# A change to a kernel

A Trainium2 kernel in raw Bass. Each change is traced through the code before it is run; then its result is given, and at the end why.

## The inputs

From the reference program:

~~~python
kernel_name = 'mk_adj_resnorm_d2_adj_r2_55b89d'
~~~

The reference program's inputs, by name, type and shape:

~~~text
x: float32 [8, 1024, 384]
adj: float32 [8, 1024, 1024]
L0_gnn_wq: float32 [384, 384]
L0_gnn_bq: float32 [384]
L0_gnn_wk: float32 [384, 384]
L0_gnn_bk: float32 [384]
L0_gnn_wv: float32 [384, 384]
L0_gnn_bv: float32 [384]
L0_gnn_wo: float32 [384, 384]
L0_gnn_bo: float32 [384]
L0_gnn_w1: float32 [384, 1536]
L0_gnn_b1: float32 [1536]
L0_gnn_w2: float32 [1536, 384]
L0_gnn_b2: float32 [384]
L0_gnn_alpha1: float32 [384]
L0_gnn_gamma1: float32 [384]
L0_gnn_alpha2: float32 [384]
L0_gnn_gamma2: float32 [384]
L1_gnn_Wq: float32 [384, 384]
L1_gnn_bq: float32 [384]
L1_gnn_Wk: float32 [384, 384]
L1_gnn_bk: float32 [384]
L1_gnn_Wv: float32 [384, 384]
L1_gnn_bv: float32 [384]
L1_gnn_beta: float32 []
~~~

## The kernel

This version passes the check below. Parts that the changes do not touch are left out, as marked.

~~~python
from contextlib import ExitStack
import concourse.bass as bass
from concourse import mybir
F32 = mybir.dt.float32
F32R = mybir.dt.float32r
ALU = mybir.AluOpType
ACT = mybir.ActivationFunctionType
P = 128
B, N, D = 8, 1024, 384
FF = 1536
QT = N // P
KT = D // P
CH = 512
NC = N // CH
TPC = CH // P
FT = FF // P
HEADS = (8, 12)
HD = (D // HEADS[0], D // HEADS[1])
GROUP = (2, 4)
VCOL = (64, 32)
RMS_EPS, LN_EPS = 1e-6, 1e-5
MASKED = -9e15
BIG = 3.0e38
STEPS = [QT * h for h in HEADS]
STEP0 = [0, STEPS[0]]
NSTEP = sum(STEPS)
GROUPS = [STEPS[l] // GROUP[l] for l in (0, 1)]
GROUP0 = [0, GROUPS[0]]
NGROUP = sum(GROUPS)
QK = 2 * KT
UNITS = ([("x", k, 0) for k in range(KT)] + [("qk", u, 0) for u in range(2)] + [("v", t, 0) for t in range(TPC - 1)]
         + [("x", k, 1) for k in range(KT)] + [("v", TPC - 1, 0)] + [("qk", u, 1) for u in range(2)]
         + [unit for j in range(QT - TPC) for unit in (("qk", 2 + j, 0), ("qk", 2 + j, 1), ("v", TPC + j, 1))])
PROJ = len(UNITS)
SPLIT = PROJ - QT
TR = 2 * NC * KT
HU = NC * FT
LAST = 4
YS = HU - LAST - 1
ROOTS = 4 * QT
AHEAD = 3
TS = AHEAD + 1
PV_PARTS = (1, 2)
PTS = 8
AS = 2
ADJ_USES = QT // AS
STAT_LAG, LN_LAG = 1, 3
def done(kind, i, c):
    return UNITS.index((kind, i, c)) + 1
def bank_of(l, n):
    return ((7, 4, 5, 6, 0, 1, 2, 3) if l == 1 else (2, 3, 0, 1, 4, 5, 6, 7))[n % 8]
def head_pieces(layer, m):
    hd, out, d = HD[layer], [], m * P
    while d < (m + 1) * P:
        n = min(hd - d % hd, (m + 1) * P - d)
        out.append((d - m * P, d // hd, d % hd, n))
        d += n
    return out
def head_tile(layer, h):
    return ((h + 1) * HD[layer] - 1) // P
def stack_copies(layer, is_k, h):
    if layer == 0:
        half = 64 * (h % 2)
        return [(0, 2, half), (1, 3, half)] if is_k else [(0, 0, half), (1, 1, half)]
    return [(0, 1, 0), (0, 1, 32), (1, 1, 64)] if is_k else [(0, 0, 0), (1, 0, 32), (0, 0, 64)]
def stack_col(layer, blk, h):
    return (blk * HEADS[0] // 2 + h // 2) * N if layer == 0 else (blk * HEADS[1] + h) * N
HELPED = (5, 12)
def stack_dmas(layer, m, is_k):
    out = []
    for row, h, off, n in head_pieces(layer, m):
        for part, blk, at in stack_copies(layer, is_k, h):
            queue = int((len(out) + 1) * HELPED[0] // HELPED[1] > len(out) * HELPED[0] // HELPED[1])
            out.append((row, n, part, blk, h, at + off, queue))
    return out
def stack_sem(layer, m, is_k):
    return 2 if (layer, m, is_k) == (1, KT - 1, 1) else is_k
def staged(layer, m, s, queue):
    tiles = [(l, i) for l in range(layer + 1) for i in range(KT if l < layer else m + 1)]
    return 16 * sum(d[-1] == queue for l, i in tiles for w in range(2) if stack_sem(l, i, w) == s
                    for d in stack_dmas(l, i, w))
def gnn_kernel(nc, x, adj, wq0, bq0, wk0, bk0, wv0, bv0, wo, bo, w1, b1, w2, b2, al1, ga1, al2, ga2,
               wq1, bq1, wk1, bk1, wv1, bv1, beta, out):
    with ExitStack() as ctx:
        def sb(name, shape, dt=F32, at=ctx):
            return at.enter_context(nc.sbuf_tensor(name, shape, dt))
        def sem(name):
            return ctx.enter_context(nc.semaphore(name))
        def dram(name, shape):
            return nc.dram_tensor(name, shape, F32, kind="Internal").ap()
# ... lines 91 to 94 left out
        X = sb("X", [P, QT, D])
        O = sb("O", [P, QT, D])
        V = sb("V", [P, QT, D])
# ... lines 98 to 103 left out
        betac, powc, epsr, epsl = (small[:, 4 * KT + FT + i:4 * KT + FT + i + 1] for i in range(4))
        ident = sb("ident", [P, P])
        nmax = sb("nmax", [P, QT, HEADS[1]])
        rsum = sb("rsum", [P, QT, HEADS[1]])
        OT = sb("OT", [P, 2, P])
        stat = sb("stat", [P, QT, 13])
        arena = sb("arena", [P, 24 * N], F32R)
        proj = ExitStack()
        stg = sb("stg", [P, 2, 2, N], F32R, proj)
        xT = sb("xT", [P, 2, KT, N], F32R, proj)
        wv = sb("wv", [P, 2, KT, D], F32R, proj)
        wqk = sb("wqk", [P, 4, 2 * KT * P], F32R, proj)
        proj.close()
        attn = ExitStack()
        PT = sb("PT", [P, PTS, QT, P], at=attn)
        T = sb("T", [P, TS, N], at=attn)
        sb("below_wqk", [P, P + P], at=attn)
        maskt = sb("maskt", [P, N], at=attn)
        A = sb("A", [P, AS, N], at=attn)
# ... lines 123 to 131 left out
        ps = ctx.enter_context(nc.psum_tensor("ps", [P, 8, CH], F32))
        def f32(ap):
            return ap.bitcast(F32)
# ... lines 135 to 149 left out
        proj_hi = sem("proj_hi")
        proj_done = sem("proj_done")
        stacked = [[sem(f"stacked_{w}_{e}") for w in ("q", "k", "last")] for e in ("sync", "gpsimd")]
        adj_in = [sem(f"adj_in{i}") for i in range(AS)]
        mask_step = sem("mask_step")
        mask_ready = sem("mask_ready")
# ... lines 156 to 176 left out
        dve_step = sem("dve_step")
# ... lines 178 to 196 left out
        def rows(w):
            return w.rearrange("(k p) n -> p k n", p=P)
        PIECES = []
# ... lines 200 to 209 left out
        NP_ = len(PIECES)
        PW = 2 * KT * D
        def split_view(i, part):
            s = arena[:, (i % 3) * PW:(i % 3 + 1) * PW]
            kind = PIECES[i][3]
            if kind == "cols":
                return s.rearrange("p (m h k c) -> p h k m c", m=KT, h=2, k=KT)[:, part]
            if kind == "rows":
                return s.rearrange("p (h k n) -> p h k n", h=2, k=KT)[:, part]
            return s.rearrange("p (f h n) -> p h f n", f=KT, h=2)[:, part]
        def raw_view(i):
            v = raw[i % 3]
            if PIECES[i][3] == "cols":
                return v.rearrange("p (k m c) -> p k m c", k=KT, m=KT)
            return v.rearrange("p (k n) -> p k n", k=KT)
        def all_split(q):
            return 16 * sum(piece_outs(j) for j in range(q, NP_, 3))
        def piece_outs(i):
            return len(PIECES[i][2])
        def outs_before(i):
            return sum(piece_outs(j) for j in range(i % 3, i + 1, 3))
        def stack(block, h):
            c = stack_col(1, block, h)
            return arena[0:96, c:c + N]
        def half_rows(block, h):
            r, c = 64 * (h % 2), stack_col(0, block, h)
            return arena[r:r + HD[0], c:c + N]
        def v_cols(layer, h):
            return slice(h * HD[layer], (h + 1) * HD[layer])
        def last_of_group(layer, s):
            return s < STEPS[layer] and s % GROUP[layer] == GROUP[layer] - 1
        def wait_alone(eng, sem_, value):
            eng.wait_ge(sem_, value)
            eng.sem_inc(waits_passed, 1)
        def first_weights(sp, l):
            for u in range(4):
                sp.dma_start(f32(wqk[:, u, :]), d_qk[l, u // 2, u % 2]).then_inc(wqk_in[u], 16)
            sp.dma_start(f32(wv[:]).rearrange("p h k n -> p (h k n)"), d_v[l]).then_inc(wv_in, 16)
        def store_and_next(sp, b, t):
            sp.wait_ge(x_free, b * QT + t + 1)
            nb = (b + 1) % B
            sp.dma_start(X[:, t, :], x[nb, t * P:(t + 1) * P, :]).then_inc(x_in[t], 16)
            sp.wait_ge(out_ready, b * QT + t + 1)
            sp.dma_start(out[b, t * P:(t + 1) * P, :], O[:, t, :]).then_inc(out_done[t], 16)
        def copy_stacks(eng, b, l, u, mine):
            m, is_k = u // 2, u % 2
            wait_alone(eng, proj_done, b * 2 * PROJ + l * PROJ + done("qk", u, 1))
            for row, n, part, blk, h, at, queue in stack_dmas(l, m, is_k):
                if queue == mine:
                    dst = arena[at:at + n, stack_col(l, blk, h):stack_col(l, blk, h) + N]
                    eng.dma_start(f32(dst), f32(staging(l, u, part)[row:row + n, :])
                                  ).then_inc(stacked[queue][stack_sem(l, m, is_k)], 16)
        def wait_stacks(eng, b, l, m, is_k):
            for s in (is_k,) if stack_sem(l, m, is_k) == is_k else (is_k, 2):
                for queue in range(2):
                    eng.wait_ge(stacked[queue][s], b * staged(1, KT - 1, s, queue) + staged(l, m, s, queue))
        def o_space(i):
            return O[:].rearrange("p t n -> p (t n)")[:, i * N:(i + 1) * N]
        def staging(l, u, part):
            if (l, u) != (1, QK - 1):
                return stg[:, u % 2, part, :]
            return wqk[:, 2:4, :].rearrange("p i n -> p (i n)")[:, 0:N] if part else o_space(0).bitcast(F32R)
        def adj_rows(l, t):
            return o_space(1) if l == 1 and t == 0 else A[:, (t + 1) % AS, :]
        def pt_slot(i):
            return (i + PTS // 2) % PTS
        def acts_b(l, i):
            return (i % 4 == 1 or i % 12 == 7) if l == 1 else i % 2 == 1
        def t_bank(i, part):
            return 4 + (2 * i + part) % 3
        def evacs_b(l, i, by):
            return sum(acts_b(l, j) == by for j in range(i))
        def wait_evac_b(eng, b, l, i, by):
            count = sum(evacs_b(l_, STEPS[l_], by) for l_ in (0, 1))
            eng.wait_ge(pt_evacB[by], b * count + l * evacs_b(0, STEPS[0], by) + evacs_b(l, i, by))
        def copied_at(l, i):
            G = GROUP[l]
            return i // G - 1 if G < i < STEPS[l] + G and i % G == G - 1 else None
        def scaled_at(l, i):
            return copied_at(l, i - 1)
        def rms(link, b, idx, t, gain):
            nc.vector.wait_ge(rms_ready, b * 2 * QT + idx + 1)
            link(nc.vector.scalar_tensor_tensor(out=O[:, t, :], in0=O[:, t, :], scalar=stat[:, t, 2:3], in1=gain,
                                                op0=ALU.mult, op1=ALU.mult))
        def layer_stats(b, src, idx, t):
            nc.vector.bn_stats(stat[:, t, 4:10], src).then_inc(stats_step, 1)
            wait_alone(nc.vector, stats_step, b * 2 * QT + idx + 1)
            nc.vector.bn_aggr(stat[:, t, 10:12], stat[:, t, 4:10]).then_inc(var_ready, 1)
        def layer_norm(b, src, dst, idx, t):
            nc.vector.wait_ge(ln_ready, b * 2 * QT + idx + 1)
            return nc.vector.tensor_scalar(dst, src, stat[:, t, 10:11], stat[:, t, 12:13], ALU.subtract, ALU.mult)
        def inverse_root(pool, b, n, src, eps, dst):
            nc.gpsimd.tensor_tensor(src, src, eps, ALU.add).then_inc(root_step, 1)
            pool.wait_ge(root_step, b * ROOTS + n)
            return nc.gpsimd.tensor_tensor(dst, src, powc, ALU.pow)
        def lo_tr(dve, b, k):
            c, kt = k % (NC * KT) // KT, k % KT
            dve.wait_ge(tr_hi, b * TR + k + 1)
            dve.tensor_tensor(xT1[:, c, 1, kt, :], ps[:, tr_bank(k), :], f32(xT1[:, c, 0, kt, :]), ALU.subtract
                              ).then_inc(tr_lo, 1)
        def tail_sum(dve, b, t):
            dve.wait_ge(pre2_ready, b * QT + t + 1)
            dve.wait_ge(y_rows, b * QT + t + 1)
            dve.tensor_tensor(O[:, t, :], ps[:, t % TPC, 0:D], O[:, t, :], ALU.add).then_inc(res_ready, 1)
        def tail_norms(dve, b, link, t):
            rms(link, b, QT + t, t, al2_b)
            dve.wait_ge(pool_step, b * QT + t + 1)
            link(dve.tensor_tensor(O[:, t, :], O[:, t, :], X[:, t, :], ALU.add))
            layer_stats(b, O[:, t, :], t, t)
        def tail_end(dve, b, t):
            layer_norm(b, O[:, t, :], X[:, t, :], t, t).then_inc(x_ready, 1)
        def lo_unit(dve, b, l, n):
            kind, i, c = UNITS[n]
            src, sl = ps[:, bank_of(l, n), :], slice(c * CH, (c + 1) * CH)
            if kind == "v":
                dve.wait_ge(proj_ready, b * 2 * PROJ + l * PROJ + n + 1)
                dve.tensor_tensor(V[:, i, :], src[:, 0:D], bvb[:, l, :], ALU.add).then_inc(proj_done, 1)
                return
            splits = sum(kind_ != "v" for kind_, _, _ in UNITS[0:n + 1])
            dve.wait_ge(proj_hi, b * 2 * SPLIT + l * SPLIT + splits)
            if kind == "x":
                dve.tensor_tensor(xT[:, 1, i, sl], src, f32(xT[:, 0, i, sl]), ALU.subtract).then_inc(proj_done, 1)
            else:
                m, is_k = i // 2, i % 2
                dve.scalar_tensor_tensor(
                    out=staging(l, i, 1)[:, sl], in0=src, scalar=bqk[:, l % 2, is_k, m:m + 1],
                    in1=f32(staging(l, i, 0)[:, sl]), op0=ALU.add, op1=ALU.subtract).then_inc(proj_done, 1)
        def feed_forward(b, link):
            dve = nc.vector
            for k in range(KT, NC * KT):
                lo_tr(dve, b, k)
            def x1(t):
                rms(link, b, t, t, al1_b)
                dve.tensor_tensor(O[:, t, :], O[:, t, :], ga1_b, ALU.add).then_inc(x1_ready, 1)
            for t in range(QT):
                dve.wait_ge(pre1_ready, b * QT + t + 1)
                dve.wait_ge(ao_ready, b * QT + t + 1)
                dve.tensor_tensor(O[:, t, :], ps[:, ao_bank(t), 0:D], O[:, t, :], ALU.add).then_inc(res_ready, 1)
                if t >= 2:
                    x1(t - 2)
# ... lines 350 to 377 left out
        def tr_bank(k):
            if k < NC * KT:
                return k
            return (7, 0, 1)[k % KT] if k < NC * KT + KT else 7
        def ao_bank(t):
            return (6 + t) % 8
        def out_stats(b, t):
            nc.vector.wait_ge(x_free, b * QT + t + 1)
            layer_stats(b, O[:, t, :], QT + t, t)
        def transposed_unit(pe, k):
            c, kt = k % (NC * KT) // KT, k % KT
            for j in range(TPC):
                mm = pe.transpose(ps[:, tr_bank(k), j * P:(j + 1) * P], O[:, c * TPC + j, kt * P:(kt + 1) * P], ident[:])
            mm.then_inc(tr_ready, 1)
        block = ctx.enter_context(nc.Block())
        @block.sync
        def _(sp):
            for t in range(QT):
                sp.dma_start(X[:, t, :], x[0, t * P:(t + 1) * P, :]).then_inc(x_in[t], 16)
            for i in range(NP_ + 2):
# ... lines 398 to 402 left out
                if j >= 0:
                    sp.wait_ge(w_lo, j + 1)
                    s = arena[:, (j % 3) * PW:(j % 3 + 1) * PW].rearrange("p (d n) -> p d n", d=piece_outs(j))
                    for d, dst in enumerate(PIECES[j][2]):
                        sp.dma_start(dst, f32(s[:, d, :])).then_inc(split_out[j % 3], 16)
                if j == NP_ - 4:
                    for q in range(3):
# ... lines 410 to 413 left out
            with nc.Fori(0, B, engines=[sp.engine], hint_back_edge=True) as b:
                for l in (0, 1):
                    if l == 1:
                        sp.wait_ge(ao_ready, b * QT + QT)
                        first_weights(sp, l)
                        sp.wait_ge(x_ready, b * QT + QT)
                        sp.dma_start(adj_rows(l, 0), adj[b, 0:P, :]).then_inc(adj_in[0], 16)
                    for u in range(QK):
                        copy_stacks(sp, b, l, u, 0)
                        if u + 4 < QK:
                            sp.wait_ge(proj_ready, b * 2 * PROJ + l * PROJ + done("qk", u, 1))
                            sp.dma_start(f32(wqk[:, u, :]), d_qk[l, (u + 4) // 2, u % 2]).then_inc(wqk_in[u], 16)
                        if u == 3 and l == 0:
                            sp.dma_start(adj_rows(l, 0), adj[b, 0:P, :]).then_inc(adj_in[0], 16)
                    if l == 1:
                        wait_stacks(sp, b, l, KT - 1, 1)
                    for t in range(1, QT):
                        if t >= AS:
                            sp.wait_ge(sum_ready, b * NSTEP + STEP0[l] + (t - AS + 1) * HEADS[l])
                        sp.dma_start(adj_rows(l, t), adj[b, t * P:(t + 1) * P, :]).then_inc(adj_in[t % AS], 16)
                        if l == 1 and t >= 3:
                            store_and_next(sp, b, t - 3)
                    if l == 0:
# ... lines 437 to 439 left out
                        for f in range(FT):
                            w = 2 * half
                            sp.dma_start(f32(arena[:, f * w:(f + 1) * w]), d_ff[f]).then_inc(ff_in[f], 16)
                    else:
                        store_and_next(sp, b, QT - 3)
# ... lines 445 to 451 left out
            for i in range(4):
                sp.wait_ge(wqk_in[i], 16 * (2 * B * (2 if i < 2 else 1) + 1))
            sp.wait_ge(wv_in, 16 * (2 * B + 1))
            for t in range(QT):
                sp.wait_ge(x_in[t], 16 * (B + 1))
        @block.gpsimd
        def _(pool):
            nc.gpsimd.memset(ident[:], 0.0).then_inc(ident_zero, 1)
            pool.wait_ge(ident_zero, 1)
            nc.gpsimd.affine_select(out=ident[:], in_=ident[:], compare_op=ALU.not_equal, fill=1.0, base=0,
# ... lines 462 to 474 left out
            pool.wait_ge(consts_in, 16 * 8)
            pool.wait_ge(bias_in, 16 * 6)
            pool.wait_ge(pconst_ready, 3)
            for q in range(3):
                pool.wait_ge(split_out[q], all_split(q))
            with nc.Fori(0, B, engines=[pool.engine], hint_back_edge=True) as b:
                for u in range(QK):
                    copy_stacks(pool, b, 0, u, 1)
                def x_plus_bo(t):
                    pool.wait_ge(tr_ready, b * TR + (t // TPC + 1) * KT)
                    nc.gpsimd.tensor_tensor(O[:, t, :], X[:, t, :], bo_b, ALU.add).then_inc(pre1_ready, 1)
                for t in range(QT - 2):
                    x_plus_bo(t)
                for t in range(QT):
# ... lines 489 to 494 left out
                for t in range(QT):
                    pool.wait_ge(tr_ready, b * TR + NC * KT + (t // TPC + 1) * KT)
                    nc.gpsimd.tensor_tensor(O[:, t, :], O[:, t, :], b2_b, ALU.add).then_inc(pre2_ready, 1)
                n = QT
# ... lines 499 to 507 left out
                def mask(t):
                    rows_, m = adj_rows(1, t), maskt[:]
                    if t == 1:
                        pool.wait_ge(proj_ready, b * 2 * PROJ + PROJ + done("qk", QK - 1, 1))
                    pool.wait_ge(mask_ready, b * QT + t)
                    wait_alone(pool, adj_in[t % AS], b * 32 * ADJ_USES + 16 * (ADJ_USES + t // AS + 1))
                    nc.gpsimd.tensor_scalar(m, rows_, 0.0, MASKED, ALU.is_le, ALU.mult).then_inc(mask_step, 1)
                    wait_alone(pool, mask_step, b * 2 * (QT - 1) + 2 * t - 1)
                    nc.gpsimd.tensor_scalar(rows_, rows_, betac[:, 0:1], None, ALU.mult).then_inc(mask_step, 1)
                    pool.wait_ge(mask_step, b * 2 * (QT - 1) + 2 * t)
                    nc.gpsimd.tensor_tensor(rows_, rows_, m, ALU.add).then_inc(mask_ready, 1)
                for u in range(QK):
                    copy_stacks(pool, b, 1, u, 1)
                for t in range(1, QT + 2):
                    if t < QT:
                        mask(t)
                    if t >= 2:
                        pool.wait_ge(norm_done, b * NGROUP + GROUP0[1] + (t - 1) * (HEADS[1] // GROUP[1]))
                        nc.gpsimd.tensor_tensor(O[:, t - 2, :], O[:, t - 2, :], X[:, t - 2, :], ALU.add).then_inc(x_free, 1)
# ... lines 527 to 530 left out
        def _(act):
# ... lines 532 to 544 left out
            def hi_unit(b, l, n):
                kind, i, c = UNITS[n]
                if kind == "v":
                    return
                act.wait_ge(proj_ready, b * 2 * PROJ + l * PROJ + n + 1)
                src, sl = ps[:, bank_of(l, n), :], slice(c * CH, (c + 1) * CH)
                if kind == "x":
                    nc.scalar.copy(xT[:, 0, i, sl], src).then_inc(proj_hi, 1)
                else:
                    m, is_k = i // 2, i % 2
                    if c == 0 and m > 0 and (l, i) != (1, QK - 1):
                        wait_stacks(act, b, l, m - 1, is_k)
                    nc.scalar.activation(staging(l, i, 0)[:, sl], src, ACT.Identity,
                                         bias=bqk[:, l, is_k, m:m + 1]).then_inc(proj_hi, 1)
            for n in range(KT):
                hi_unit(0, 0, n)
            def hi_tr(b, k):
                act.wait_ge(tr_ready, b * TR + k + 1)
                nc.scalar.copy(xT1[:, k % (NC * KT) // KT, 0, k % KT, :], ps[:, tr_bank(k), :]).then_inc(tr_hi, 1)
            with nc.Fori(0, B, engines=[act.engine], hint_back_edge=True) as b:
                for l in (0, 1):
# ... lines 566 to 568 left out
                    for i in range(-2, n + GROUP[l] + 2):
                        g = copied_at(l, i)
                        if g is not None:
                            act.wait_ge(pv_ready, b * NGROUP + GROUP0[l] + g + 1)
                            if g >= 2:
                                act.wait_ge(ob_ready, b * NGROUP + GROUP0[l] + g - 1)
                            nc.scalar.copy(OT[:, g % 2, :], ps[:, 7, 0:P]).then_inc(ot_evac, 1)
                        if i == n:
                            for k in range(KT):
# ... lines 578 to 581 left out
                        if 0 <= i < n:
# ... lines 583 to 590 left out
                            if acts_b(l, i):
                                act.wait_ge(pt_ready, b * 2 * NSTEP + 2 * (STEP0[l] + i) + 2)
                                nc.scalar.copy(PT[:, pt_slot(i), 4:8, :],
                                               ps[:, t_bank(i, 1), :].rearrange("p (k q) -> p k q", k=4)
                                               ).then_inc(pt_evacB[1], 1)
                        s = i + 2
                        if s < n:
                            t, h = s // HEADS[l], s % HEADS[l]
                            act.wait_ge(sum_ready, b * NSTEP + STEP0[l] + s + 1)
                            nc.scalar.activation(T[:, s % TS, :], T[:, s % TS, :], ACT.Exp, bias=nmax[:, t, h:h + 1],
                                                 scale=-1.0, accum_out=rsum[:, t, h:h + 1]).then_inc(exp_ready, 1)
                    if l == 0:
                        def square(idx, t):
                            act.wait_ge(res_ready, b * 2 * QT + idx + 1)
                            if idx >= 1:
                                act.wait_ge(sq_ready, b * 2 * QT + idx)
                            nc.scalar.activation(sq, O[:, t, :], ACT.Square, scale=float(D) ** -0.5,
                                                 accum_out=stat[:, t, 0:1]).then_inc(sq_ready, 1)
# ... lines 609 to 615 left out
                        for k in range(HU):
# ... lines 617 to 619 left out
                            if k >= 2:
                                act.wait_ge(h_lo, b * HU + k - 1)
                            nc.scalar.activation(hs[:, k % 2, :], bank, ACT.Silu, bias=b1c[:, f:f + 1]).then_inc(silu_ready, 1)
                            if k >= LAST:
                                if k - LAST == FT - 1:
                                    act.wait_ge(y_rows, b * QT + TPC)
                                else:
                                    act.wait_ge(y_step, b * YS + k - LAST + 1 - (k - LAST >= FT))
                            nc.scalar.activation(hT[:, k % LAST, 0, :], bank, ACT.Silu, bias=b1c[:, f:f + 1]).then_inc(h_hi, 1)
                            if 2 <= k < 2 + KT:
                                hi_tr(b, NC * KT + KT + k - 2)
# ... lines 631 to 637 left out
        def _(dve):
# ... lines 639 to 645 left out
            LINKS = QT * 3 + 1
            with nc.Fori(0, B, engines=[dve.engine], hint_back_edge=True) as b:
                chain = [0]
                def link(ins):
                    chain[0] += 1
                    ins.then_inc(dve_step, 1)
                    dve.wait_ge(dve_step, b * LINKS + chain[0])
                for l in (0, 1):
                    for n in range(KT, PROJ):
                        lo_unit(dve, b, l, n)
                        if l == 1 and n == PROJ - QT:
                            dve.wait_ge(adj_in[0], b * 32 * ADJ_USES + 16 * (ADJ_USES + 1))
                            link(dve.tensor_scalar(o_space(2), adj_rows(1, 0), 0.0, MASKED, ALU.is_le, ALU.mult))
                            dve.scalar_tensor_tensor(out=adj_rows(1, 0), in0=adj_rows(1, 0), scalar=betac[:, 0:1],
                                                     in1=o_space(2), op0=ALU.mult, op1=ALU.add).then_inc(mask_ready, 1)
                    n = STEPS[l]
                    G, hd, vc = GROUP[l], HD[l], VCOL[l]
                    for i in range(-AHEAD, n + G + 2 + LN_LAG + 1):
# ... lines 664 to 674 left out
                        if s < n:
                            t, h = s // HEADS[l], s % HEADS[l]
                            if h == 0:
                                if l == 1:
                                    dve.wait_ge(mask_ready, b * QT + t + 1)
                                else:
                                    dve.wait_ge(adj_in[t % AS], b * 32 * ADJ_USES + 16 * (t // AS + 1))
                            if s >= TS:
                                dve.wait_ge(pt_ready, b * 2 * NSTEP + 2 * (STEP0[l] + s - TS) + 2)
                            wait_alone(dve, scores_ready, b * NSTEP + STEP0[l] + s + 1)
                            nc.vector.tensor_tensor_reduce(
                                T[:, s % TS, :].rearrange("p (a n) -> p a n", a=2), ps[:, 2 * (s % 2):2 * (s % 2) + 2, :],
                                adj_rows(l, t).rearrange("p (a n) -> p a n", a=2), -1.0, BIG, ALU.add, ALU.min,
                                nmax[:, t, h:h + 1]).then_inc(sum_ready, 1)
                        if 0 <= i < n and not acts_b(l, i):
                            dve.wait_ge(pt_ready, b * 2 * NSTEP + 2 * (STEP0[l] + i) + 2)
                            if i >= PTS:
                                dve.wait_ge(pv_ready, b * NGROUP + GROUP0[l] + (i - PTS) // G + 1)
                            if i == PTS // 2:
                                for q in range(2):
                                    wait_stacks(dve, b, l, KT - 1, q)
                            nc.vector.tensor_copy(PT[:, pt_slot(i), 4:8, :],
                                                  ps[:, t_bank(i, 1), :].rearrange("p (k q) -> p k q", k=4)
                                                  ).then_inc(pt_evacB[0], 1)
# ... lines 699 to 722 left out
        def _(pe):
            pe.wait_ge(consts_ready, 1)
            def split_product(dst, a_hi, a_lo, b_hi, b_lo, first, last):
                pe.matmul(dst, a_hi, b_hi, start=first, stop=False)
                pe.matmul(dst, a_hi, b_lo, start=False, stop=False)
                return pe.matmul(dst, a_lo, b_hi, start=False, stop=last)
            def project(b, l, n):
                kind, i, c = UNITS[n]
                at = bank_of(l, n)
                bank = ps[:, at, :]
                if n >= 8:
                    pe.wait_ge(proj_done, b * 2 * PROJ + l * PROJ + n - 7)
                elif l == 1:
                    if 1 <= n <= 3:
                        pe.wait_ge(h_hi, b * HU + HU - 3 + n)
                    elif at < 4:
                        pe.wait_ge(res_ready, b * 2 * QT + QT + TPC + at + 1)
                if kind == "x":
                    for j in range(TPC):
                        t = c * TPC + j
                        if i == 0:
                            if l != 1:
                                pe.wait_ge(x_in[t], b * 16 + 16 + l // 2 * 16)
                            else:
                                pe.wait_ge(x_ready, b * QT + t + 1)
                        mm = pe.transpose(bank[:, j * P:(j + 1) * P], X[:, t, i * P:(i + 1) * P], ident[:])
                elif kind == "qk":
                    if c == 0:
                        per = (2 if i % 4 < 2 else 1)
                        pe.wait_ge(wqk_in[i % 4], b * 32 * per + l * 16 * per + 16 * (i // 4 + 1))
                    if i == 0:
                        pe.wait_ge(proj_done, b * 2 * PROJ + l * PROJ + done("x", KT - 1, c))
                    w = wqk[:, i % 4, :].rearrange("p (h k c) -> p h k c", h=2, k=KT)
                    sl = slice(c * CH, (c + 1) * CH)
                    for k in range(KT):
                        mm = split_product(bank, w[:, 0, k, :], w[:, 1, k, :], xT[:, 0, k, sl], xT[:, 1, k, sl],
                                           k == 0, k == KT - 1)
                else:
                    if i == 0:
                        pe.wait_ge(wv_in, b * 32 + l * 16 + 16)
                    sl = slice(i * P, (i + 1) * P)
                    for k in range(KT):
                        mm = split_product(bank[:, 0:D], xT[:, 0, k, sl], xT[:, 1, k, sl], wv[:, 0, k, :], wv[:, 1, k, :],
                                           k == 0, k == KT - 1)
                mm.then_inc(proj_ready, 1)
            for n in range(KT):
                project(0, 0, n)
            with nc.Fori(0, B, engines=[pe.engine], hint_back_edge=True) as b:
                for l in (0, 1):
                    for n in range(KT, PROJ):
                        project(b, l, n)
                    n, G, vc = STEPS[l], GROUP[l], VCOL[l]
                    pe.wait_ge(proj_done, b * 2 * PROJ + (l + 1) * PROJ)
                    for i in range(-AHEAD, n + G + 2):
                        s = i + AHEAD
                        if l == 0 and s < n and s % 2 == 0:
                            t, h = s // HEADS[0], s % HEADS[0]
                            if s >= 2:
                                pe.wait_ge(sum_ready, b * NSTEP + s)
# ... lines 782 to 792 left out
                        if l == 1 and s < n:
# ... lines 794 to 796 left out
                            if t == 0 and (h == 0 or head_tile(l, h) > head_tile(l, h - 1)):
                                for q in range(2):
                                    wait_stacks(pe, b, l, head_tile(l, h), q)
                            for c in range(NC):
                                sl = slice(c * CH, (c + 1) * CH)
                                mm = pe.matmul(ps[:, 2 * (s % 2) + c, :], stack(0, h)[:, t * P:(t + 1) * P],
                                               stack(1, h)[:, sl], start=True, stop=True)
                            mm.then_inc(scores_ready, 1)
                        if 0 <= i < n:
                            pe.wait_ge(exp_ready, b * NSTEP + STEP0[l] + i + 1)
                            for part in range(2):
                                if part == 0 and i >= 2:
                                    wait_evac_b(pe, b, l, i - 1, acts_b(l, i - 2))
                                if part == 1 and i >= 1:
                                    pe.wait_ge(pt_evacA, b * NSTEP + STEP0[l] + i)
                                for k in range(4):
                                    kk = part * 4 + k
                                    mm = pe.transpose(ps[:, t_bank(i, part), k * P:(k + 1) * P],
                                                      T[:, i % TS, kk * P:(kk + 1) * P], ident[:])
                                mm.then_inc(pt_ready, 1)
                        g = copied_at(l, i)
                        if g is not None:
                            pe.wait_ge(ot_evac, b * NGROUP + GROUP0[l] + g + 1)
                            pe.transpose(ps[:, 7, 0:P], OT[:, g % 2, :], ident[:]).then_inc(ob_ready, 1)
                        if i == n:
                            pe.wait_ge(sum_ready, b * NSTEP + STEP0[l] + n)
                            if l == 0:
                                pe.wait_ge(norm_done, b * NGROUP + GROUPS[0] // NC)
                            for k in range(KT):
                                if l == 0:
# ... lines 827 to 830 left out
                        if G <= i < n + G and i % every == 0:
                            g, part = i // G - 1, i % G // every
                            if part == 0:
                                pe.wait_ge(pt_evacA, b * NSTEP + STEP0[l] + i)
                                for by in range(2):
                                    wait_evac_b(pe, b, l, i, by)
                                if g >= 1:
                                    pe.wait_ge(norm_done, b * NGROUP + GROUP0[l] + g)
                            for k in range(part * QT // PV_PARTS[l], (part + 1) * QT // PV_PARTS[l]):
                                for j in range(G):
                                    s2 = g * G + j
                                    mm = pe.matmul(ps[j * vc:j * vc + HD[l], 7, 0:P],
                                                   V[:, k, v_cols(l, s2 % HEADS[l])],
                                                   PT[:, pt_slot(s2), k, :], start=(k == 0), stop=(k == QT - 1))
                            if part == PV_PARTS[l] - 1:
                                mm.then_inc(pv_ready, 1)
                    def last_banks_read():
                        pe.wait_ge(norm_done, b * NGROUP + GROUP0[l] + GROUPS[l])
                    if l == 1:
                        last_banks_read()
                    if l == 0:
                        pe.wait_ge(wo_in, b * 16 + 16)
                        for t in range(QT):
# ... lines 854 to 865 left out
                            if t == QT - 2:
                                pe.wait_ge(x1_ready, b * QT + TPC)
                                for k in range(KT):
                                    transposed_unit(pe, NC * KT + k)
                        def hidden(k):
                            c, f = k // FT, k % FT
                            if f == 0:
                                pe.wait_ge(tr_lo, b * TR + NC * KT + (c + 1) * KT)
                            if c == 0:
                                pe.wait_ge(ff_in[f], b * 16 + 16)
# ... lines 876 to 884 left out
                        def result(k, tiles):
                            c, f = k // FT, k % FT
                            w = arena[:, f * 2 * half + half:(f + 1) * 2 * half].rearrange("p (h n) -> p h n", h=2)
                            for j in tiles:
                                if c > 0 and f == 0:
                                    pe.wait_ge(res_ready, b * 2 * QT + QT + (c - 1) * TPC + j + 1)
                                sl = slice(j * P, (j + 1) * P)
                                mm = split_product(ps[:, j, 0:D], hT[:, k % LAST, 0, sl], hT[:, k % LAST, 1, sl],
                                                   w[:, 0, :], w[:, 1, :], f == 0, f == FT - 1)
                                if f == FT - 1:
                                    mm.then_inc(y_rows, 1)
                            return mm
                        hidden(0)
                        hidden(1)
                        for k in range(HU - LAST):
# ... lines 900 to 904 left out
                            if k < KT:
                                pe.wait_ge(x1_ready, b * QT + QT)
                                if k > 0:
                                    pe.wait_ge(tr_lo, b * TR + NC * KT + KT + k)
                                transposed_unit(pe, NC * KT + KT + k)
                        for k in range(HU - LAST + 2, HU):
# ... lines 911 to 919 left out
_INS = ['x', 'adj'] + ['L0_gnn_' + n for n in _L0] + ['L1_gnn_' + n for n in _L1]
def kernel(**inputs):
# ... lines 922 to 927 left out
    for name in _INS:
# ... lines 929 to 932 left out
        args.append(nc.dram_tensor(f"in_{name}", a.shape, _mybir.dt.from_np(a.dtype), kind="ExternalInput").ap())
    o = nc.dram_tensor("out_0", (B, N, D), _mybir.dt.float32, kind="ExternalOutput").ap()
# ... lines 935 to 938 left out
~~~

## The check

Each version is built for the chip and then run in the instruction-level simulator with its race detector on. The run must end, and the outputs must be finite and agree with the reference within bounds. A version can fail by a data race, a semaphore race, a deadlock, NaN or inf, wrong values, a read of memory that it has not written, or a refusal by the build. The simulator fills memory that was never written with NaN and refuses most reads of bytes that still belong to an earlier tile.

## Change 1, to the kernel above

~~~diff
--- before.py
+++ after.py
@@ -29,10 +29,15 @@
 NGROUP = sum(GROUPS)
 QK = 2 * KT
 UNITS = ([("x", k, 0) for k in range(KT)] + [("qk", u, 0) for u in range(2)] + [("v", t, 0) for t in range(TPC - 1)]
-         + [("x", k, 1) for k in range(KT)] + [("v", TPC - 1, 0)] + [("qk", u, 1) for u in range(2)]
-         + [unit for j in range(QT - TPC) for unit in (("qk", 2 + j, 0), ("qk", 2 + j, 1), ("v", TPC + j, 1))])
+         + [("x", k, 1) for k in range(KT)] + [("qk", u, 1) for u in range(2)]
+         + [("qk", 2, 0), ("qk", 2, 1), ("v", TPC - 1, 0)] + [("qk", u, c) for u in range(3, QK) for c in range(NC)]
+         + [("v", t, 1) for t in range(TPC, QT)])
 PROJ = len(UNITS)
 SPLIT = PROJ - QT
+VLATE = PROJ - TPC
+LATE = (4, 3)
+PE_LATE = ({-3: (0, 1), -1: (2, 3)}, {-3: (1,), -2: (2, 3)})
+DVE_LATE = ({-2: (0, 1), -1: (2,), 0: (3,)}, {-3: (1,), -2: (2, 3)})
 TR = 2 * NC * KT
 HU = NC * FT
 LAST = 4
@@ -48,7 +53,11 @@
 def done(kind, i, c):
     return UNITS.index((kind, i, c)) + 1
 def bank_of(l, n):
+    if n >= VLATE:
+        return ((7, 4, 5, 6) if l == 1 else (6, 4, 5, 7))[n - VLATE]
     return ((7, 4, 5, 6, 0, 1, 2, 3) if l == 1 else (2, 3, 0, 1, 4, 5, 6, 7))[n % 8]
+def last_in_bank(l, n, bank):
+    return max((m for m in range(n) if bank_of(l, m) == bank), default=None)
 def head_pieces(layer, m):
     hd, out, d = HD[layer], [], m * P
     while d < (m + 1) * P:
@@ -66,12 +75,14 @@
 def stack_col(layer, blk, h):
     return (blk * HEADS[0] // 2 + h // 2) * N if layer == 0 else (blk * HEADS[1] + h) * N
 HELPED = (5, 12)
+COPIES = [(u, c) for c in range(NC) for u in range(2)] + [(u, 0) for u in range(2, QK)]
 def stack_dmas(layer, m, is_k):
     out = []
-    for row, h, off, n in head_pieces(layer, m):
-        for part, blk, at in stack_copies(layer, is_k, h):
-            queue = int((len(out) + 1) * HELPED[0] // HELPED[1] > len(out) * HELPED[0] // HELPED[1])
-            out.append((row, n, part, blk, h, at + off, queue))
+    for c in range(NC if m == 0 else 1):
+        for row, h, off, n in head_pieces(layer, m):
+            for part, blk, at in stack_copies(layer, is_k, h):
+                queue = int((len(out) + 1) * HELPED[0] // HELPED[1] > len(out) * HELPED[0] // HELPED[1])
+                out.append((row, n, part, blk, h, at + off, c, queue))
     return out
 def stack_sem(layer, m, is_k):
     return 2 if (layer, m, is_k) == (1, KT - 1, 1) else is_k
@@ -107,6 +118,10 @@
         rsum = sb("rsum", [P, QT, HEADS[1]])
         OT = sb("OT", [P, 2, P])
         stat = sb("stat", [P, QT, 13])
+        first = ExitStack()
+        sb("below_T0", [P, 20 * N], at=first)
+        T0 = sb("T0", [P, TS, N], at=first)
+        first.close()
         arena = sb("arena", [P, 24 * N], F32R)
         proj = ExitStack()
         stg = sb("stg", [P, 2, 2, N], F32R, proj)
@@ -251,13 +266,15 @@
             sp.dma_start(X[:, t, :], x[nb, t * P:(t + 1) * P, :]).then_inc(x_in[t], 16)
             sp.wait_ge(out_ready, b * QT + t + 1)
             sp.dma_start(out[b, t * P:(t + 1) * P, :], O[:, t, :]).then_inc(out_done[t], 16)
-        def copy_stacks(eng, b, l, u, mine):
+        def copy_stacks(eng, b, l, u, chunk, mine):
             m, is_k = u // 2, u % 2
-            wait_alone(eng, proj_done, b * 2 * PROJ + l * PROJ + done("qk", u, 1))
-            for row, n, part, blk, h, at, queue in stack_dmas(l, m, is_k):
-                if queue == mine:
-                    dst = arena[at:at + n, stack_col(l, blk, h):stack_col(l, blk, h) + N]
-                    eng.dma_start(f32(dst), f32(staging(l, u, part)[row:row + n, :])
+            cols = slice(chunk * CH, (chunk + 1) * CH) if m == 0 else slice(0, N)
+            wait_alone(eng, proj_done, b * 2 * PROJ + l * PROJ + done("qk", u, chunk if m == 0 else 1))
+            for row, n, part, blk, h, at, c, queue in stack_dmas(l, m, is_k):
+                if queue == mine and (m > 0 or c == chunk):
+                    col = stack_col(l, blk, h)
+                    dst = arena[at:at + n, col + cols.start:col + cols.stop]
+                    eng.dma_start(f32(dst), f32(staging(l, u, part)[row:row + n, cols])
                                   ).then_inc(stacked[queue][stack_sem(l, m, is_k)], 16)
         def wait_stacks(eng, b, l, m, is_k):
             for s in (is_k,) if stack_sem(l, m, is_k) == is_k else (is_k, 2):
@@ -268,9 +285,13 @@
         def staging(l, u, part):
             if (l, u) != (1, QK - 1):
                 return stg[:, u % 2, part, :]
-            return wqk[:, 2:4, :].rearrange("p i n -> p (i n)")[:, 0:N] if part else o_space(0).bitcast(F32R)
+            return o_space(2 * part).bitcast(F32R)
         def adj_rows(l, t):
-            return o_space(1) if l == 1 and t == 0 else A[:, (t + 1) % AS, :]
+            return o_space(1) if l == 1 and t == 0 else A[:, (t + 1 - l) % AS, :]
+        def t_slot(l, s):
+            if l == 0:
+                return T0[:, s % TS, :]
+            return PT[:, 2 + s, :, :].rearrange("p k q -> p (k q)") if s < 2 else T[:, s % TS, :]
         def pt_slot(i):
             return (i + PTS // 2) % PTS
         def acts_b(l, i):
@@ -331,6 +352,8 @@
                 dve.tensor_tensor(xT[:, 1, i, sl], src, f32(xT[:, 0, i, sl]), ALU.subtract).then_inc(proj_done, 1)
             else:
                 m, is_k = i // 2, i % 2
+                if (l, i, c) == (1, QK - 1, 0):
+                    dve.wait_ge(mask_ready, b * QT + 1)
                 dve.scalar_tensor_tensor(
                     out=staging(l, i, 1)[:, sl], in0=src, scalar=bqk[:, l % 2, is_k, m:m + 1],
                     in1=f32(staging(l, i, 0)[:, sl]), op0=ALU.add, op1=ALU.subtract).then_inc(proj_done, 1)
@@ -418,16 +441,14 @@
                         first_weights(sp, l)
                         sp.wait_ge(x_ready, b * QT + QT)
                         sp.dma_start(adj_rows(l, 0), adj[b, 0:P, :]).then_inc(adj_in[0], 16)
-                    for u in range(QK):
-                        copy_stacks(sp, b, l, u, 0)
-                        if u + 4 < QK:
+                    for u, c in COPIES:
+                        copy_stacks(sp, b, l, u, c, 0)
+                        if u + 4 < QK and c == 1:
                             sp.wait_ge(proj_ready, b * 2 * PROJ + l * PROJ + done("qk", u, 1))
                             sp.dma_start(f32(wqk[:, u, :]), d_qk[l, (u + 4) // 2, u % 2]).then_inc(wqk_in[u], 16)
-                        if u == 3 and l == 0:
-                            sp.dma_start(adj_rows(l, 0), adj[b, 0:P, :]).then_inc(adj_in[0], 16)
-                    if l == 1:
-                        wait_stacks(sp, b, l, KT - 1, 1)
-                    for t in range(1, QT):
+                        if u == 3:
+                            sp.dma_start(adj_rows(l, l), adj[b, l * P:(l + 1) * P, :]).then_inc(adj_in[l], 16)
+                    for t in range(1 + l, QT):
                         if t >= AS:
                             sp.wait_ge(sum_ready, b * NSTEP + STEP0[l] + (t - AS + 1) * HEADS[l])
                         sp.dma_start(adj_rows(l, t), adj[b, t * P:(t + 1) * P, :]).then_inc(adj_in[t % AS], 16)
@@ -478,8 +499,8 @@
             for q in range(3):
                 pool.wait_ge(split_out[q], all_split(q))
             with nc.Fori(0, B, engines=[pool.engine], hint_back_edge=True) as b:
-                for u in range(QK):
-                    copy_stacks(pool, b, 0, u, 1)
+                for u, c in COPIES:
+                    copy_stacks(pool, b, 0, u, c, 1)
                 def x_plus_bo(t):
                     pool.wait_ge(tr_ready, b * TR + (t // TPC + 1) * KT)
                     nc.gpsimd.tensor_tensor(O[:, t, :], X[:, t, :], bo_b, ALU.add).then_inc(pre1_ready, 1)
@@ -516,8 +537,8 @@
                     nc.gpsimd.tensor_scalar(rows_, rows_, betac[:, 0:1], None, ALU.mult).then_inc(mask_step, 1)
                     pool.wait_ge(mask_step, b * 2 * (QT - 1) + 2 * t)
                     nc.gpsimd.tensor_tensor(rows_, rows_, m, ALU.add).then_inc(mask_ready, 1)
-                for u in range(QK):
-                    copy_stacks(pool, b, 1, u, 1)
+                for u, c in COPIES:
+                    copy_stacks(pool, b, 1, u, c, 1)
                 for t in range(1, QT + 2):
                     if t < QT:
                         mask(t)
@@ -597,7 +618,7 @@
                         if s < n:
                             t, h = s // HEADS[l], s % HEADS[l]
                             act.wait_ge(sum_ready, b * NSTEP + STEP0[l] + s + 1)
-                            nc.scalar.activation(T[:, s % TS, :], T[:, s % TS, :], ACT.Exp, bias=nmax[:, t, h:h + 1],
+                            nc.scalar.activation(t_slot(l, s), t_slot(l, s), ACT.Exp, bias=nmax[:, t, h:h + 1],
                                                  scale=-1.0, accum_out=rsum[:, t, h:h + 1]).then_inc(exp_ready, 1)
                     if l == 0:
                         def square(idx, t):
@@ -651,7 +672,7 @@
                     ins.then_inc(dve_step, 1)
                     dve.wait_ge(dve_step, b * LINKS + chain[0])
                 for l in (0, 1):
-                    for n in range(KT, PROJ):
+                    for n in range(KT, PROJ - LATE[l]):
                         lo_unit(dve, b, l, n)
                         if l == 1 and n == PROJ - QT:
                             dve.wait_ge(adj_in[0], b * 32 * ADJ_USES + 16 * (ADJ_USES + 1))
@@ -681,11 +702,15 @@
                                     dve.wait_ge(adj_in[t % AS], b * 32 * ADJ_USES + 16 * (t // AS + 1))
                             if s >= TS:
                                 dve.wait_ge(pt_ready, b * 2 * NSTEP + 2 * (STEP0[l] + s - TS) + 2)
+                            if l == 1 and s == 0:
+                                wait_stacks(dve, b, 1, 1, 1)
                             wait_alone(dve, scores_ready, b * NSTEP + STEP0[l] + s + 1)
                             nc.vector.tensor_tensor_reduce(
-                                T[:, s % TS, :].rearrange("p (a n) -> p a n", a=2), ps[:, 2 * (s % 2):2 * (s % 2) + 2, :],
+                                t_slot(l, s).rearrange("p (a n) -> p a n", a=2), ps[:, 2 * (s % 2):2 * (s % 2) + 2, :],
                                 adj_rows(l, t).rearrange("p (a n) -> p a n", a=2), -1.0, BIG, ALU.add, ALU.min,
                                 nmax[:, t, h:h + 1]).then_inc(sum_ready, 1)
+                        for v in DVE_LATE[l].get(i, ()):
+                            lo_unit(dve, b, l, VLATE + v)
                         if 0 <= i < n and not acts_b(l, i):
                             dve.wait_ge(pt_ready, b * 2 * NSTEP + 2 * (STEP0[l] + i) + 2)
                             if i >= PTS:
@@ -730,8 +755,9 @@
                 kind, i, c = UNITS[n]
                 at = bank_of(l, n)
                 bank = ps[:, at, :]
-                if n >= 8:
-                    pe.wait_ge(proj_done, b * 2 * PROJ + l * PROJ + n - 7)
+                before = last_in_bank(l, n, at)
+                if before is not None:
+                    pe.wait_ge(proj_done, b * 2 * PROJ + l * PROJ + before + 1)
                 elif l == 1:
                     if 1 <= n <= 3:
                         pe.wait_ge(h_hi, b * HU + HU - 3 + n)
@@ -769,10 +795,10 @@
                 project(0, 0, n)
             with nc.Fori(0, B, engines=[pe.engine], hint_back_edge=True) as b:
                 for l in (0, 1):
-                    for n in range(KT, PROJ):
+                    for n in range(KT, PROJ - LATE[l]):
                         project(b, l, n)
                     n, G, vc = STEPS[l], GROUP[l], VCOL[l]
-                    pe.wait_ge(proj_done, b * 2 * PROJ + (l + 1) * PROJ)
+                    pe.wait_ge(proj_done, b * 2 * PROJ + l * PROJ + 1 + max(last_in_bank(l, VLATE, a) for a in range(4)))
                     for i in range(-AHEAD, n + G + 2):
                         s = i + AHEAD
                         if l == 0 and s < n and s % 2 == 0:
@@ -802,9 +828,13 @@
                                 mm = pe.matmul(ps[:, 2 * (s % 2) + c, :], stack(0, h)[:, t * P:(t + 1) * P],
                                                stack(1, h)[:, sl], start=True, stop=True)
                             mm.then_inc(scores_ready, 1)
+                        for v in PE_LATE[l].get(i, ()):
+                            project(b, l, VLATE + v)
                         if 0 <= i < n:
                             pe.wait_ge(exp_ready, b * NSTEP + STEP0[l] + i + 1)
                             for part in range(2):
+                                if 2 * i + part < 3:
+                                    pe.wait_ge(proj_done, b * 2 * PROJ + l * PROJ + 1 + last_in_bank(l, PROJ, t_bank(i, part)))
                                 if part == 0 and i >= 2:
                                     wait_evac_b(pe, b, l, i - 1, acts_b(l, i - 2))
                                 if part == 1 and i >= 1:
@@ -812,7 +842,7 @@
                                 for k in range(4):
                                     kk = part * 4 + k
                                     mm = pe.transpose(ps[:, t_bank(i, part), k * P:(k + 1) * P],
-                                                      T[:, i % TS, kk * P:(kk + 1) * P], ident[:])
+                                                      t_slot(l, i)[:, kk * P:(kk + 1) * P], ident[:])
                                 mm.then_inc(pt_ready, 1)
                         g = copied_at(l, i)
                         if g is not None:
@@ -836,6 +866,8 @@
                                     wait_evac_b(pe, b, l, i, by)
                                 if g >= 1:
                                     pe.wait_ge(norm_done, b * NGROUP + GROUP0[l] + g)
+                                else:
+                                    pe.wait_ge(proj_done, b * 2 * PROJ + (l + 1) * PROJ)
                             for k in range(part * QT // PV_PARTS[l], (part + 1) * QT // PV_PARTS[l]):
                                 for j in range(G):
                                     s2 = g * G + j
~~~

### Trace

1. The hunks in order.
 - UNITS is reordered; VLATE, LATE, PE_LATE and DVE_LATE are added. The last four V units move into the attention loop.
 - bank_of gives the late units fixed banks; last_in_bank is new.
 - stack_dmas emits the m = 0 copies in two column chunks; COPIES gives the order.
 - T0 is a second T for layer 0, laid over arena columns 20N to 24N.
 - copy_stacks takes a chunk; staging(1, 5, 1) moves from wqk to o_space(2); adj_rows swaps slot parity for layer 1; t_slot is new.
 - lo_unit waits on mask_ready before ("qk", 5, 0) of layer 1.
 - sync: adj row l is loaded at u == 3; the final wait_stacks is removed.
 - pool: COPIES loops. Scalar, vector and PE use t_slot, late units and per-bank waits.

2. Unit indices. x0 is 0-2; qk0, qk1 chunk 0 are 3, 4; v0-2 are 5-7; x1 is 8-10; qk0, qk1 chunk 1 are 11, 12; qk2 is 13, 14; v3 is 15; qk3 is 16, 17; qk4 is 18, 19; qk5 is 20, 21; v4-7 are 22-25. PROJ = 26, VLATE = 22, SPLIT = 18. LATE is (4, 3), so layer 0 runs n to 21 early and layer 1 to 22. PE_LATE[1] and DVE_LATE[1] hold 1, 2, 3, which matches.

3. Does the PE order match every proj_done count? Layer 0 banks for n%8 are (2,3,0,1,4,5,6,7): n = 16..21 take 2,3,0,1,4,5. Late units take 6,4,5,7. Unit 22 waits for 14 (bank 6), 23 for 20, 24 for 21, 25 for 15. Layer 1: n = 16..21 take 7,4,5,6,0,1; late units take 7,4,5,6, waiting on 16 to 19. The DVE does units in ascending order, so the counts mean what they say.

4. Scores use banks 0 to 3. The layer 0 wait is on max(last in banks 0..3) = 19, so +1 = 20; layer 1's last units there are 20 (bank 0), 21 (bank 1), 14, 15, giving 22. Both counts come from lo_unit, which follows ACT's hi copy. This closes.

5. Could late units deadlock the loop? Layer 0, PE at i = -3 issues the scores of s = 0, then units 22 and 23. The DVE at i = -3 consumes s = 0, then i = -2 does units 22, 23, i = -1 does 24, i = 0 does 25. PE at i = -1 projects 24, 25: they need units 21 and 15, already done. At i = 0 the first transposes use t_bank(0,0) = 4 and t_bank(0,1) = 5, and t_bank(1,0) = 6. The waits are on last_in_bank(0, 26, 4) = 23, bank 5 = 24, bank 6 = 22. The DVE does 24 at i = -1, after the sum for s = 2, which PE issues at or before i = -1. At i = 0 the DVE's sum of s = 3 comes before unit 25. PE issues s = 2, 3 together at i = -1 in layer 0, after waiting on sum_ready for s = 1 or so. Nothing loops. Layer 1: PE at -3 does unit 23, at -2 units 24, 25; the DVE does 23 at -3 and 24, 25 at -2. The same order holds.

6. Bank 7 holds unit 25 in layer 0 and unit 22 in layer 1. The first PV product (g = 0, part 0) waits on proj_done at (l+1)·26, which covers bank 7 and every V. Bank 6 in layer 1 is last used by unit 25, and t_bank(1,0) waits for it. PE's next visit to bank 6 is covered by the pt_evac waits.

7. T0. sb names before it: first opens with below_T0 of 20N fp32 columns, then T0 of 4N; first.close() frees both, and arena (24N) takes the same start. T0 is therefore arena columns 20N to 24N. Layer 0 stacks use stack_col up to (blk·4 + 3)·N for blk 0..3, so columns 0 to 16N: no overlap. Does layer 1's stack, up to 24N, or ff weights at arena columns from 0, meet T0? FT = 12 slices of w = 2·half; half is not printed, though result's view shows it holds (h n) with two halves of D, so half = 768 and w = 1536, total 18432 = 18N. Below 20N. The load phase writes arena by PW = 2304 thirds, 6912 columns, also below 20N.

8. Layer 1 stacks, columns 20N to 24N, are k heads 8 to 11. They are written after layer 0's attention has ended and through the copies waiting on proj_done of layer 1. The next batch's T0 write at s = 0 needs layer 1's readers done: PE's score matmuls of layer 1 precede the sums the DVE waited on. Both are ordered by scores_ready.

9. Why was T moved for layer 0? T lies over the projection space (stg, xT, wv, wqk), as PT and T come from attn. Late V units read xT and wv while attention begins, so bytes count. Projection: stg 4N = 4096 columns, xT 6N = 6144 (4096 to 10240), wv 2304 (10240 to 12544), wqk 4·768 = 3072 (12544 to 15616). Attention: PT 8·1024 = 8192 (0 to 8192), T 4096 (8192 to 12288), below_wqk 256 (to 12544), maskt 1024 (12544 to 13568), A 2048 (13568 to 15616). So maskt covers wqk slot 0 and a third of slot 1; A[0] is 13568 to 14592, in slots 1 (13312 to 14080) and 2; A[1] is 14592 to 15616, in slots 2 and 3 (14848 on).

10. Adjacency slots. Layer 0 row t sits in A[(t+1)%2]: row 0 in A[1], slots 2, 3, loaded after u == 3. COPIES ends (0,0),(1,0),(0,1),(1,1),(2,0),(3,0),(4,0),(5,0). At u == 3 the queue has waited on proj_done of ("qk", 3, 1), so slots 2 and 3 are read out. Row 1 goes to A[0], after u = 5 is done: slots 0, 1 read. In layer 1 row 1 uses A[(1+1-1)%2] = A[1], at u == 3 as well, with adj_in[1]; row 2 goes to A[0] on adj_in[0], t ≥ AS, waiting for row 0's sums. Slots t % AS match. maskt is written by mask(1) after proj_ready of ("qk", 5, 1), so slots 0 and 1 are read.

11. adj_in[0] counting: the DVE waits for b·128 + 16·(4+1) = 80 for layer 1 row 0. Layer 0 gives four. Layer 1 row 1 adds to adj_in[1] as its fifth. Is layer 0's last use waited on first? The DVE waits per row at h == 0, so yes.

12. Layer 1 staging(1, 5): part 0 in o_space(0), part 1 now in o_space(2), which is O columns 2048 to 3072, also the DVE's mask scratch at n == PROJ - QT = 18. O holds 3072 columns, so o_space(2) is its last third. lo_unit for n = 20 now waits mask_ready b·8 + 1, raised by the DVE op that reads o_space(2). That closes the overwrite. O's last tail reads were on the DVE before it, and they are ordered by x_ready: sync waits for it before loading row 0, and the DVE waits on adj_in[0] before it writes the scratch. O row 0, over part 0, is first rewritten by a norm after the DVE's i == 4 wait_stacks(KT - 1), which covers semaphore 2.

13. The removed `wait_stacks(sp, b, l, KT - 1, 1)` guarded A against staging in wqk. No DMA now reads wqk, so its reason is gone.

14. Layer 1's t_slot for s = 0, 1 is PT[2], PT[3], columns 2048 to 4096, which is exactly stg[:, 1]. Its DMA readers are u = 1 and u = 3 (u = 5 uses O). `wait_stacks(dve, b, 1, 1, 1)` waits for tile 1's k copies on both queues. Semaphore 1 has no later layer 1 increments, as tile 2's k copies use semaphore 2. PT slots 2 and 3 are next written at i = 6 and 7, gated by pt_ready, long after the transposes of 0 and 1.

15. T[2] and T[3] at s = 2, 3 are columns 10240 to 12288, inside wv. Are late V units still reading wv? The DVE finishes lo_unit for 24 and 25 at i = -2, waiting on proj_ready, and writes s = 2 at i = -1. Closed. PT slots 4 to 7 cover xT columns 4096 to 8192, and their evacuations wait on pt_ready of transposes issued after all late units; the Trainium skill's tensor-engine page says matmuls start and complete in program order.

16. Chunked copies. stack_dmas for m = 0 lists both chunks, and staged counts d[-1], still the queue. Could m = 1 increments satisfy an m = 0 wait? hi_unit for ("qk", 2, 0) waits wait_stacks(m - 1), both chunks, before staging, so m = 1 copies start afterwards. Chunk 1 reads other columns than chunk 0 and its copies need only units 11 and 12, ahead of unit 13, so ACT's wait cannot lock. The DMA page's warning about two DMAs sharing a semaphore is met because waits ask for full totals.

17. The wqk reload for u = 0, 1 happens at c == 1, after proj_ready of chunk 1. Units 18 to 21 then wait wqk_in. The order holds.

18. Left out: the next batch's weight loads (445 to 451), wo's place, and lines 583 to 590. They could matter to T0 and to the swapped A parity, but the printed lines give no conflict.

19. Forecast: no fault found. The riskiest new access is layer 1's T in PT[2] and PT[3] over stg, closed by `wait_stacks(dve, b, 1, 1, 1)`; next is o_space(2), closed by the mask_ready wait. The version is expected to pass, with residual doubt over the unseen lines.

Verdict before the run: it passes the check (chance of passing: 77 in 100).

### Result

The version passed the check. It also gave the right result on a Trainium2 chip.

## Why change 1 passed

A near version failed with a data race:

~~~text
RaceCondition: Single-core race (core 0)
WRITE(O) without proper synchronization with prior op READ(O) which is DVE instruction #394, but this WRITE is only synchronized with DVE instructions through #393.
[cut]
~~~

From that version to this one:

~~~diff
--- before.py
+++ after.py
@@ -353,4 +353,6 @@
             else:
                 m, is_k = i // 2, i % 2
+                if (l, i, c) == (1, QK - 1, 0):
+                    dve.wait_ge(mask_ready, b * QT + 1)
                 dve.scalar_tensor_tensor(
                     out=staging(l, i, 1)[:, sl], in0=src, scalar=bqk[:, l % 2, is_k, m:m + 1],
~~~

`staging` now returns `o_space(2 * part)`, so the low half of `("qk", 5)` in layer 1 goes into `o_space(2)`, where the DVE also keeps its mask scratch. At n = 18 a linked `tensor_scalar` writes that scratch, and `scalar_tensor_tensor(out=adj_rows(1, 0)` reads it with `in1=o_space(2)` and raises `mask_ready`. Unit 19 follows, and unit 20 writes its half of `staging(l, i, 1)`, columns 2048 to 2560 of O.

The near version lacks only `dve.wait_ge(mask_ready, b * QT + 1)`. Its message reports a write of O against a read by DVE instruction #394, synchronized only through #393. Likely #394 is the masking op and #393 the linked `tensor_scalar`; the message does not name the lines. The wait covers the reader itself, since that op's own increment is what it awaits.

The deciding rule comes from the message: an overwrite must be synchronized with the earlier reader, on the same DVE too. What the near version does on a chip was not run. This version was right on one.

Another shared space, `t_slot` over `stg[:, 1]`, is held by `wait_stacks(dve, b, 1, 1, 1)`.

The trace in hindsight. The forecast was right. Step 12 decided it: it found the scratch in `o_space(2)` and the `mask_ready` wait, the very line missing from the near version. Step 10, "Row 1 goes to A[0], after u = 5 is done: slots 0, 1 read", names the wrong slots: A[0], columns 13568 to 14592, spans slots 1 and 2, last read by u = 5 and u = 2, so the order still holds. Step 1, "The last four V units move into the attention loop", is true of layer 0 only: `LATE[1]` is 3, so in layer 1 unit 22 stays before the loop, as step 2 says. Step 17, "Units 18 to 21 then wait wqk_in", is false: under `if c == 0` only units 18 and 20 wait, and 19 and 21 follow them. Step 12's norm placement, step 5's layer 0 score pairs and step 18 rested on left-out lines; the result settles step 18's doubt for these inputs.

To carry over. When a change moves a staging buffer onto a region that the same engine uses as scratch, look for a wait that covers the last reader, such as one on its own increment, or an explicit drain, since a wait only through the op before it leaves the overwrite unordered for the race detector.
